# A change to a kernel

A Trainium2 kernel in raw Bass. Each change is traced through the code before it is run; then its result is given, and at the end why.

## The kernel

This version passes the check below. Parts that the changes do not touch are left out, as marked.

~~~python
from contextlib import ExitStack
# ... lines 2 to 7 stand in the diff
def vit_tower(
    nc: bass.Bass,
    x: bass.AP,
    cls_tok: bass.AP,
    W: bass.AP,
    b: bass.AP,
    cls_token: bass.AP,
    pos_embed: bass.AP,
    W_attn: bass.AP,
    b_attn: bass.AP,
    W_proj: bass.AP,
    b_proj: bass.AP,
    phi: bass.AP,
    ln_g: bass.AP,
    ln_b: bass.AP,
    w1: bass.AP,
    b1: bass.AP,
    w2: bass.AP,
    b2: bass.AP,
    out: bass.AP,
):
    B, IMG, _, CH = x.shape
    EMB, PD = W.shape
    PATCH = 16
    SIDE = IMG // PATCH
    NPATCH = SIDE * SIDE
    TOK = NPATCH + 2
    TT = TOK // 2
    HP = NPATCH // 2
    HI = SIDE // 2
    PX = PATCH * CH
    HEADS = 12
    WIN = 6
    HS = EMB // HEADS
    HG = 4
    GROUPS = HEADS // HG
    FC = 96
    NX, NPX, _ = phi.shape
    SLOTS = NX * NPX
    SJ = SLOTS // 128
    HID = w1.shape[2]
    HC = HID // 128
    ROWS = B * NPX
    RJ = ROWS // 128
    KC = PD // 128
    CAUS = 3 * TT
    SCALE = float(HS) ** -0.5
    NEG = -1.0e30
    EPS = 1e-5
    EPS_NORM = 1e-6
    assert TOK == 2 * TT and EMB == 2 * FC and SJ * 16 == 128 and RJ == 8 and B % 2 == 0 and NX % 2 == 0
    ctx = ExitStack()
    with ctx:
        def sb(name, shape, dtype=F32):
            return ctx.enter_context(nc.sbuf_tensor(name, shape, dtype))
        def sbp(phase, name, shape, dtype=F32):
            return phase.enter_context(nc.sbuf_tensor(name, shape, dtype))
        def sem(name):
            return ctx.enter_context(nc.semaphore(name))
        def wait_past(eng, signal, value):
            if not (isinstance(value, int) and value <= 0):
                eng.wait_ge(signal, value)
        ctx.enter_context(nc.allow_non_contiguous_dma(reason="small biases, transposed once"))
        xs_d = nc.dram_tensor("xs_scratch", (NX, B, NPX, EMB), F32, kind="Internal").ap()
        ys_d = nc.dram_tensor("ys_scratch", (NX, B, NPX, EMB), F32, kind="Internal").ap()
        ct_d = nc.dram_tensor("combine_scratch", (B, 128, SJ * TOK), F32, kind="Internal").ap()
        h2_d = nc.dram_tensor("residual_scratch", (B, TT, 2 * EMB), F32, kind="Internal").ap()
        ps = ctx.enter_context(nc.psum_tensor("ps", [128, 8, 512], F32))
        ident = sb("ident", [128, 128])
# ... lines 77 to 83 stand in the diff
        posb = sb("posb", [TT, 2, EMB])
        phiT = sb("phiT", [FC, 2, SJ, 128])
# ... lines 86 to 91 stand in the diff
        phase_a = ExitStack()
        ctx.enter_context(phase_a)
        xin = sbp(phase_a, "xin", [HP, 2, PD])
        xT = sbp(phase_a, "xT", [128, KC, TOK])
        h = sbp(phase_a, "h", [TT, 2, EMB])
        hb = sbp(phase_a, "hb", [TT, 2, EMB])
        st1 = sbp(phase_a, "st1", [TT, 2, 6])
        mv1 = sbp(phase_a, "mv1", [TT, 2, 2])
        ve1 = sbp(phase_a, "ve1", [TT, 2])
# ... lines 101 to 108 stand in the diff
        PT = sbp(phase_a, "PT", [TT, 3, HEADS, TT])
        rden = sbp(phase_a, "rden", [TT, 2, HEADS])
        on = sbp(phase_a, "on", [TT, 2, EMB])
        onT = sbp(phase_a, "onT", [FC, 2, TOK])
        h2 = sbp(phase_a, "h2", [TT, 2, EMB])
        st2 = sbp(phase_a, "st2", [TT, 2, 6])
        mv2 = sbp(phase_a, "mv2", [TT, 2, 2])
        ve2 = sbp(phase_a, "ve2", [TT, 2])
        rs2 = sbp(phase_a, "rs2", [TT, 2])
        xn2 = sbp(phase_a, "xn2", [TT, 2, EMB + 1])
        xn2T = sbp(phase_a, "xn2T", [FC, 2, TOK])
        LT = sbp(phase_a, "LT", [128, SJ, TOK])
        slot_max = sbp(phase_a, "slot_max", [128, SJ])
        tok_part = sbp(phase_a, "tok_part", [128, TOK])
        tok_max = sbp(phase_a, "tok_max", [TT, 2])
        tok_bc = sbp(phase_a, "tok_bc", [128, TOK])
        tok_diag = sbp(phase_a, "tok_diag", [TT, 2, TT])
        Td = sbp(phase_a, "Td", [128, SJ, TOK])
        CT = sbp(phase_a, "CT", [128, SJ, TOK])
        E = sbp(phase_a, "E", [TT, 2, SLOTS])
        rz = sbp(phase_a, "rz", [128, SJ])
        xs = sbp(phase_a, "xs", [128, SJ, EMB])
        DMA_LOADS = sem("setup_loaded")
        wraw = S[0:FC, :, :].rearrange("p a c -> p (a c)")[:, 0:2 * PD].rearrange("p (h f) -> p h f", h=2)
        wre = PT[0:FC, :, :, :].rearrange("p a b c -> p (a b c)")[:, 0:2 * PD].rearrange("p (h f) -> p h f", h=2)
        phin = LT[:, :, :].rearrange("p a c -> p (a c)")[:, 0:SJ * EMB].rearrange("p (j d) -> p j d", j=SJ)
        phisq = Td[:, :, :].rearrange("p a c -> p (a c)")[:, 0:SJ * EMB].rearrange("p (j d) -> p j d", j=SJ)
# ... lines 136 to 141 stand in the diff
        braw = E[0:NX, 0, EMB:2 * EMB]
        b1raw = E[0:NX, 1, 0:HID]
        s_memset = sem("setup_memset")
        s_ident = sem("setup_ident")
        s_maskset = sem("setup_maskset")
        s_reorder = sem("setup_reorder")
        s_phisq = sem("setup_phisq")
        s_par2 = sem("setup_parity2")
        s_par = sem("setup_parity")
        s_phisum = sem("setup_phisum")
        s_phieps = sem("setup_phieps")
        s_phipow = sem("setup_phipow")
        s_newton = sem("setup_newton")
        s_phin = sem("setup_phin")
        s_sT = sem("setup_transposed")
        s_sE = sem("setup_evacuated")
        s_posb = sem("setup_posb")
        N_LOADS = 0
        with nc.Block() as blk:
            loads = [
                (wraw, W.rearrange("(h p) f -> p h f", p=FC)),
                (watt[0:FC, :, :], W_attn.rearrange("(h p) f -> p h f", p=FC)),
                (watt[FC:FC + 1, 0, :], b_attn.unsqueeze(0)),
                (wproj[:, :, :], W_proj.rearrange("(h p) f -> p h f", p=FC)),
                (phin, phi.rearrange("n p d -> (n p) d").rearrange("(q j) d -> q j d", j=SJ)),
                (graw, ln_g), (braw, ln_b), (b1raw, b1),
                (bproj[:, :], b_proj.partition_broadcast(TT)),
                (posb[1:TT, 0, :], pos_embed[0, 0:TT - 1, :]),
                (posb[:, 1, :], pos_embed[0, TT - 1:TOK - 1, :]),
                (posadd[0:1, 0, :], cls_tok[0]),
                (posadd[1:2, 0, :], cls_token[0]),
                (posadd[2:TT, 0, :], b.partition_broadcast(TT - 2)),
                (posadd[:, 1, :], b.partition_broadcast(TT)),
            ]
            N_LOADS = len(loads)
            @blk.sync
            def _(sp):
                sp.wait_ge(s_memset, 1)
                for dst, src in loads:
                    sp.dma_start(dst, src).then_inc(DMA_LOADS, 16)
# ... lines 182 to 204 stand in the diff
                dve.memset(vaug[:, :, HEADS:, :], 0.0)
                dve.memset(xn2[:, :, :], 1.0)
                dve.memset(xn1T[FC:FC + 1, 0, :], 1.0)
# ... lines 208 to 214 stand in the diff
                for hh in range(2):
# ... lines 216 to 228 stand in the diff
                dve.tensor_scalar(phirs, ps[:, 0:4, 0:2 * EMB].rearrange("p k (j d) -> p k j d", j=2),
                                  EPS_NORM, None, ALU.add).then_inc(s_phieps, 1)
                dve.wait_ge(s_phipow, 1)
                dve.reciprocal(phihalf, phihalf).then_inc(s_newton, 1)
                dve.wait_ge(s_newton, 1)
                dve.tensor_tensor(phisq, phihalf, phihalf, ALU.mult).then_inc(s_newton, 1)
                dve.wait_ge(s_newton, 2)
                dve.scalar_tensor_tensor(out=phisq, in0=phisq, scalar=-0.5, in1=phirs, op0=ALU.mult,
                                         op1=ALU.mult).then_inc(s_newton, 1)
                dve.wait_ge(s_newton, 3)
                dve.scalar_tensor_tensor(out=phihalf, in0=phisq, scalar=1.5, in1=phihalf, op0=ALU.add,
                                         op1=ALU.mult).then_inc(s_newton, 1)
                dve.wait_ge(s_newton, 4)
                dve.tensor_tensor(phin, phin, phihalf, ALU.mult).then_inc(s_phin, 1)
                dve.wait_ge(s_sT, 1)
                dve.tensor_copy(WT[:, :, :], ps[:, 4:7, 0:2 * EMB].rearrange("p k (c e) -> p k c e", c=2)
                                ).then_inc(s_sE, 1)
                dve.wait_ge(s_sT, 2)
                dve.tensor_copy(gT[:, :, :], ps[0:FC, 7, 0:2 * NX].rearrange("p (c n) -> p c n", c=2))
                dve.tensor_copy(bT[:, :, :], ps[0:FC, 7, 2 * NX:4 * NX].rearrange("p (c n) -> p c n", c=2))
                dve.tensor_copy(b1T[:, :, :], ps[:, 7, 4 * NX:7 * NX].rearrange("p (c n) -> p c n", c=HC)
                                ).then_inc(s_sE, 1)
                dve.wait_ge(s_sT, 3)
                dve.tensor_copy(phiT[:, :, :, :], ps[0:FC, 0:4, :].rearrange("p k n -> p (k n)")
                                ).then_inc(s_sE, 1)
            @blk.scalar
            def _(act):
                act.wait_ge(s_phieps, 1)
                act.activation(phihalf, phirs, ACT.Sqrt).then_inc(s_phipow, 1)
            @blk.tensor
# ... lines 259 to 265 stand in the diff
                                          wre[:, hh, k * 128:(k + 1) * 128], ident[0:FC, 0:FC])
                mm.then_inc(s_sT, 1)
                for n, (src, parts, width) in enumerate(
                        [(graw[:, 0:FC], FC, 0), (graw[:, FC:], FC, 0), (braw[:, 0:FC], FC, 0), (braw[:, FC:], FC, 0)]
                        + [(b1raw[:, c * 128:(c + 1) * 128], 128, 0) for c in range(HC)]):
                    mm = pe.transpose(ps[0:parts, 7, n * NX:(n + 1) * NX], src, ident[0:NX, 0:NX])
                mm.then_inc(s_sT, 1)
                pe.wait_ge(s_par, 1)
                pe.wait_ge(s_phisq, 1)
                for k in range(4):
                    mm = pe.matmul(ps[:, k, 0:2 * EMB], parity, phisq[:, 2 * k:2 * k + 2, :],
                                   start=True, stop=True)
                mm.then_inc(s_phisum, 1)
                pe.wait_ge(s_phin, 1)
                pe.wait_ge(s_phieps, 1)
                for hh in range(2):
                    for j in range(SJ):
                        k = hh * SJ + j
                        mm = pe.transpose(ps[0:FC, k // 4, (k % 4) * 128:(k % 4 + 1) * 128],
                                          phin[:, j, hh * FC:(hh + 1) * FC], ident[:, :])
                mm.then_inc(s_sT, 1)
        x_loaded = sem("x_loaded")
        xT_ready = sem("xT_ready")
        xT_copied = sem("xT_copied")
        Z_ready = sem("Z_ready")
        h_ready = sem("h_ready")
        hb_ready = sem("hb_ready")
        st1_ready = sem("st1_ready")
        mv1_ready = sem("mv1_ready")
        ve1_ready = sem("ve1_ready")
        rs1_ready = sem("rs1_ready")
        xn1_ready = sem("xn1_ready")
# ... lines 298 to 306 stand in the diff
        S_masked = sem("S_masked")
        mx_ready = sem("mx_ready")
        S_shifted = sem("S_shifted")
        P_ready = sem("P_ready")
        PT_ready = sem("PT_ready")
        PT_copied = sem("PT_copied")
        O_ready = sem("O_ready")
        rden_ready = sem("rden_ready")
        on_ready = sem("on_ready")
        onT_ready = sem("onT_ready")
        onT_copied = sem("onT_copied")
        proj_ready = sem("proj_ready")
        h2_ready = sem("h2_ready")
        h2_stored = sem("h2_stored")
        st2_ready = sem("st2_ready")
        mv2_ready = sem("mv2_ready")
        ve2_ready = sem("ve2_ready")
        rs2_ready = sem("rs2_ready")
        xn2_ready = sem("xn2_ready")
        xn2T_ready = sem("xn2T_ready")
        xn2T_copied = sem("xn2T_copied")
        LT_ready = sem("LT_ready")
        LT_copied = sem("LT_copied")
        smax_ready = sem("smax_ready")
        tpart_ready = sem("tpart_ready")
        tpartT_ready = sem("tpartT_ready")
        tmax_ready = sem("tmax_ready")
        tdiag_ready = sem("tdiag_ready")
        tbc_ready = sem("tbc_ready")
        tbc_copied = sem("tbc_copied")
        U_ready = sem("U_ready")
        CT_ready = sem("CT_ready")
        CT_stored = sem("CT_stored")
        Td_ready = sem("Td_ready")
        TdT_ready = sem("TdT_ready")
        E_ready = sem("E_ready")
        Xs_ready = sem("Xs_ready")
        rz_ready = sem("rz_ready")
        xs_ready = sem("xs_ready")
# ... lines 346 to 354 stand in the diff
                pe.wait_ge(x_loaded, (i + 1) * (16 * SIDE))
                wait_past(pe, E_ready, i - 1)
                for k in range(KC):
                    for t in range(2):
                        mm = pe.transpose(ps[:, 3 + k // 2, (k % 2) * NPATCH + t * HP:(k % 2) * NPATCH + (t + 1) * HP],
                                          xin[:, t, k * 128:(k + 1) * 128], ident[0:HP, 0:HP])
                mm.then_inc(xT_ready, 1)
            @staticmethod
            def embed(pe, i):
                pe.wait_ge(xT_copied, i + 1)
                for t in range(2):
                    for k in range(KC):
                        mm = pe.matmul(ps[0:TT, 4, t * EMB:(t + 1) * EMB], xT[:, k, t * TT:(t + 1) * TT],
                                       WT[:, k, :], start=(k == 0), stop=(k == KC - 1))
                mm.then_inc(Z_ready, 1)
            @staticmethod
            def turn(pe, i, src, bank, ready, done):
                pe.wait_ge(ready, i + 1)
                for t in range(2):
                    for c in range(2):
                        mm = pe.transpose(ps[0:FC, bank, c * TOK + t * TT:c * TOK + (t + 1) * TT],
                                          src[:, t, c * FC:(c + 1) * FC], ident[0:TT, 0:TT])
                mm.then_inc(done, 1)
            @staticmethod
            def qk(pe, i, j):
                if j == 0:
                    pe.wait_ge(xn1T_copied, i + 1)
# ... lines 382 to 388 stand in the diff
            @staticmethod
            def v(pe, i):
                wait_past(pe, h2_ready, i)
                for t in range(2):
                    for c in range(2):
                        n = FC + 1 - c
                        mm = pe.matmul(ps[0:TT, 0, t * EMB:(t + 1) * EMB], xn1T[0:n, c, t * TT:(t + 1) * TT],
                                       watt[0:n, c, 2 * EMB:3 * EMB], start=(c == 0), stop=(c == 1))
                mm.then_inc(v_ready, 1)
# ... lines 398 to 413 stand in the diff
                pe.wait_ge(P_ready, i * GROUPS + j + 1)
                if j == 0:
                    pe.wait_ge(S_masked, (i + 1) * GROUPS * 2)
                elif j == 1:
                    pe.wait_ge(h_ready, embedded)
                else:
                    pe.wait_ge(PT_copied, i * GROUPS + j - 1)
                for c in range(3):
                    for g in range(HG):
                        mm = pe.transpose(ps[0:TT, 3 * (j % 2) + c, g * TT:(g + 1) * TT],
                                          S[:, HG * j + g, c * TT:(c + 1) * TT], ident[0:TT, 0:TT])
                mm.then_inc(PT_ready, 1)
            @staticmethod
            def weigh(pe, i, part):
                pe.wait_ge(PT_copied, i * GROUPS + 2 + part)
                W1 = HS + 1
                for n in (range(2 * HG), range(2 * HG, HEADS))[part]:
                    for t in range(2):
                        o = ps[0:TT, 3 + t, n * W1:(n + WIN) * W1]
                        for kt in range(t + 1):
                            mm = pe.matmul(o, PT[:, t + kt, n, :], vaug[:, kt, n:n + WIN, :],
                                           start=(kt == 0), stop=(kt == t))
                if part == 1:
                    mm.then_inc(O_ready, 1)
            @staticmethod
            def proj(pe, i):
                pe.wait_ge(onT_copied, i + 1)
                for t in range(2):
                    for c in range(2):
                        mm = pe.matmul(ps[0:TT, 0, t * EMB:(t + 1) * EMB], onT[:, c, t * TT:(t + 1) * TT],
                                       wproj[:, c, :], start=(c == 0), stop=(c == 1))
                mm.then_inc(proj_ready, 1)
        class act_att:
            @staticmethod
            def patches(act, i):
                act.wait_ge(xT_ready, i + 1)
                wait_past(act, Z_ready, i)
                for k in range(3):
                    cp = act.activation(xT[:, 2 * k:2 * k + 2, 2:TOK], seg(3 + k, NPATCH), ACT.Copy)
                cp.then_inc(xT_copied, 1)
            @staticmethod
            def turn(act, i, dst, bank, ready, done, free=None):
                act.wait_ge(ready, i + 1)
                if free is not None:
                    wait_past(act, free, i)
                act.activation(dst[0:FC, :, :], ps[0:FC, bank, 0:2 * TOK].rearrange("p (c t) -> p c t", c=2),
                               ACT.Copy).then_inc(done, 1)
            @staticmethod
# ... lines 462 to 471 stand in the diff
                s = S[:, HG * j:HG * (j + 1), :]
                act.activation(s, s, ACT.Exp).then_inc(P_ready, 1)
            @staticmethod
            def probs_turn(act, i, j):
                act.wait_ge(PT_ready, i * GROUPS + j + 1)
                if j == 0:
                    wait_past(act, O_ready, i)
                act.activation(PT[:, :, HG * j:HG * (j + 1), :].rearrange("p c g t -> p c (g t)"),
                               ps[0:TT, 3 * (j % 2):3 * (j % 2) + 3, 0:HG * TT],
                               ACT.Copy).then_inc(PT_copied, 1)
        def layernorm_stats(dve, i, src, st, mv, src_ready, st_ready, mv_ready):
            dve.wait_ge(src_ready, i + 1)
            for t in range(2):
                s_ = dve.bn_stats(st[:, t, :], src[:, t, :])
            s_.then_inc(st_ready, 1)
            dve.wait_ge(st_ready, i + 1)
            dve.memset(spare[:, :], 0.0)
            for t in range(2):
                s_ = dve.bn_aggr(mv[:, t, :], st[:, t, :])
            s_.then_inc(mv_ready, 1)
        class dve_att:
            @staticmethod
            def embed(dve, i):
                dve.wait_ge(Z_ready, i + 1)
                wait_past(dve, hb_ready, i)
                dve.tensor_tensor(h[:, :, :], ps[0:TT, 4, 0:2 * EMB].rearrange("p (t e) -> p t e", t=2),
                                  posb[:, :, :], ALU.add).then_inc(h_ready, 1)
                layernorm_stats(dve, i, h, st1, mv1, h_ready, st1_ready, mv1_ready)
            @staticmethod
            def norm1(dve, i):
                dve.wait_ge(rs1_ready, i + 1)
                wait_past(dve, xn1T_ready, i)
                for t in range(2):
                    s_ = dve.tensor_scalar(xn1[:, t, :], h[:, t, :], mv1[:, t, 0:1], rs1[:, t:t + 1],
                                           ALU.subtract, ALU.mult)
# ... lines 507 to 517 stand in the diff
                                ps[0:TT, 0, 0:2 * EMB].rearrange("p (t n r) -> p t n r", t=2, r=HS)
                                ).then_inc(v_copied, 1)
            @staticmethod
            def softmax(dve, i, j):
                n = i * GROUPS + j + 1
                s = S[:, HG * j:HG * (j + 1), :]
                dve.wait_ge(S_ready, n)
                wait_past(dve, PT_ready, i * GROUPS)
                dve.scalar_tensor_tensor(out=s[:, :, 0:TT],
                                         in0=ps[0:TT, 0, 0:HG * TT].rearrange("p (g t) -> p g t", g=HG),
                                         scalar=SCALE, in1=mask[:, 0:TT].unsqueeze(1).broadcast_to([TT, HG, TT]),
                                         op0=ALU.mult, op1=ALU.add).then_inc(S_masked, 1)
                dve.scalar_tensor_tensor(out=s[:, :, TT:],
                                         in0=ps[0:TT, 1:3, :].rearrange("p b (g t) -> p (b g) t", g=2)[:, :, 0:TOK],
                                         scalar=SCALE, in1=mask[:, TT:].unsqueeze(1).broadcast_to([TT, HG, TOK]),
                                         op0=ALU.mult, op1=ALU.add).then_inc(S_masked, 1)
                dve.wait_ge(S_masked, 2 * n)
                for t in range(2):
                    m = dve.tensor_reduce(mx[:, t, HG * j:HG * (j + 1)], s[:, :, t * TT:(2 * t + 1) * TT], AX.X,
                                          ALU.max)
                m.then_inc(mx_ready, 1)
                dve.wait_ge(mx_ready, n)
                for t in range(2):
                    w = (t + 1) * TT
                    sh = dve.tensor_tensor(s[:, :, t * TT:t * TT + w], s[:, :, t * TT:t * TT + w],
                                           mx[:, t, HG * j:HG * (j + 1)].unsqueeze(2).broadcast_to([TT, HG, w]),
                                           ALU.subtract)
                sh.then_inc(S_shifted, 1)
            @staticmethod
            def weigh(dve, i):
                dve.wait_ge(O_ready, i + 1)
                o = ps[0:TT, 3:5, 0:HEADS * (HS + 1)].rearrange("p t (n r) -> p t n r", n=HEADS)
                dve.reciprocal(rden[:, :, :], o[:, :, :, HS]).then_inc(rden_ready, 1)
                dve.wait_ge(rden_ready, i + 1)
                wait_past(dve, onT_ready, i)
                for t in range(2):
                    m = dve.tensor_tensor(on[:, t, :].rearrange("p (n r) -> p n r", r=HS), o[:, t, :, 0:HS],
                                          rden[:, t, :].unsqueeze(2).broadcast_to([TT, HEADS, HS]), ALU.mult)
                m.then_inc(on_ready, 1)
            @staticmethod
            def resid(dve, i):
                dve.wait_ge(proj_ready, i + 1)
                dve.wait_ge(hb_ready, i + 1)
                wait_past(dve, h2_stored, i * 16)
                dve.tensor_tensor(h2[:, :, :], ps[0:TT, 0, 0:2 * EMB].rearrange("p (t e) -> p t e", t=2),
                                  hb[:, :, :], ALU.add).then_inc(h2_ready, 1)
                layernorm_stats(dve, i, h2, st2, mv2, h2_ready, st2_ready, mv2_ready)
            @staticmethod
            def norm2(dve, i):
                dve.wait_ge(rs2_ready, i + 1)
                wait_past(dve, Xs_ready, i * 4)
                for t in range(2):
                    s_ = dve.tensor_scalar(xn2[:, t, 0:EMB], h2[:, t, :], mv2[:, t, 0:1], rs2[:, t:t + 1],
                                           ALU.subtract, ALU.mult)
                s_.then_inc(xn2_ready, 1)
        def pool_rstd(pool, i, mv, ve, rs, mv_ready, ve_ready, rs_ready, reader):
            pool.wait_ge(mv_ready, i + 1)
            pool.tensor_tensor(ve[:, :], mv[:, :, 1], eps_ln[0:TT, 0:2], ALU.add).then_inc(ve_ready, 1)
            pool.wait_ge(ve_ready, i + 1)
            wait_past(pool, reader, i)
            pool.tensor_tensor(rs[:, :], ve[:, :], minus_half[0:TT, 0:2], ALU.pow).then_inc(rs_ready, 1)
        class pe_moe:
            @staticmethod
            def logits(pe, i, k):
                if k == 0:
                    pe.wait_ge(xn2T_copied, i + 1)
                if k == 2:
                    wait_past(pe, xs_ready, i * 4)
                for j in (2 * k, 2 * k + 1):
                    for c in range(2):
                        mm = pe.matmul(ps[:, 4 + k, (j % 2) * TOK:(j % 2 + 1) * TOK], phiT[:, c, j, :],
                                       xn2T[:, c, :], start=(c == 0), stop=(c == 1))
                mm.then_inc(LT_ready, 1)
            @staticmethod
            def tokmax_turn(pe, i):
                pe.wait_ge(tpart_ready, i + 1)
                for t in range(2):
                    mm = pe.transpose(ps[0:TT, 5, t * 128:(t + 1) * 128], tok_part[:, t * TT:(t + 1) * TT],
                                      ident[:, :])
                mm.then_inc(tpartT_ready, 1)
            @staticmethod
            def tokmax_spread(pe, i):
                pe.wait_ge(tdiag_ready, i + 1)
                for t in range(2):
                    mm = pe.matmul(ps[:, 5, 256 + t * TT:256 + (t + 1) * TT], ones[:, :], tok_diag[:, t, :],
                                   start=True, stop=True)
                mm.then_inc(tbc_ready, 1)
            @staticmethod
            def shifted_turn(pe, i):
                pe.wait_ge(Td_ready, 2 * (i + 1))
                pe.wait_ge(LT_copied, (i + 1) * 4)
                for t in range(2):
                    for j in range(SJ):
                        mm = pe.transpose(ps[0:TT, 4 + 2 * t + j // 4, (j % 4) * 128:(j % 4 + 1) * 128],
                                          Td[:, j, t * TT:(t + 1) * TT], ident[:, :])
# ... lines 613 to 625 left out
        class act_moe:
            @staticmethod
            def logits(act, i, k):
# ... lines 629 to 632 left out
                act.activation(LT[:, 2 * k:2 * k + 2, :], seg(4 + k), ACT.Copy).then_inc(LT_copied, 1)
            @staticmethod
            def spread(act, i):
                act.wait_ge(tbc_ready, i + 1)
                wait_past(act, U_ready, i)
                act.activation(tok_bc[:, :], ps[:, 5, 256:256 + TOK], ACT.Copy).then_inc(tbc_copied, 1)
# ... lines 639 to 648 left out
        class dve_moe:
            @staticmethod
            def slotmax(dve, i, half):
                js = slice(half * SJ // 2, (half + 1) * SJ // 2)
                dve.wait_ge(LT_copied, i * 4 + 2 * (half + 1))
                dve.tensor_reduce(slot_max[:, js], LT[:, js, :], AX.X, ALU.max).then_inc(smax_ready, 1)
            @staticmethod
            def shift(dve, i, half):
# ... lines 657 to 659 left out
                dve.tensor_tensor(Td[:, js, :], LT[:, js, :],
                                  slot_max[:, js].unsqueeze(2).broadcast_to([128, SJ // 2, TOK]),
                                  ALU.subtract).then_inc(Td_ready, 1)
            @staticmethod
            def tokpart(dve, i):
                wait_past(dve, tpartT_ready, i)
                dve.tensor_reduce(tok_part[:, :], LT[:, :, :].rearrange("p j t -> p t j"), AX.X,
                                  ALU.max).then_inc(tpart_ready, 1)
            @staticmethod
            def tokmax(dve, i):
                dve.wait_ge(tpartT_ready, i + 1)
                dve.tensor_reduce(tok_max[:, :], ps[0:TT, 5, 0:256].rearrange("p (t n) -> p t n", t=2), AX.X,
                                  ALU.max).then_inc(tmax_ready, 1)
                dve.wait_ge(tmax_ready, i + 1)
                for t in range(2):
                    d = dve.tensor_scalar(tok_diag[:, t, :], ident[0:TT, 0:TT], tok_max[:, t:t + 1], None,
                                          ALU.mult)
                d.then_inc(tdiag_ready, 1)
            @staticmethod
            def dispatch(dve, i, k):
# ... lines 680 to 682 left out
                dve.reciprocal(rz[:, 2 * k:2 * k + 2], o[:, :, EMB]).then_inc(rz_ready, 1)
# ... lines 684 to 686 left out
                dve.tensor_tensor(xs[:, 2 * k:2 * k + 2, :], o[:, :, 0:EMB],
                                  rz[:, 2 * k:2 * k + 2].unsqueeze(2).broadcast_to([128, 2, EMB]),
                                  ALU.mult).then_inc(xs_ready, 1)
        def load_x(sp, i):
            for r in range(SIDE):
# ... lines 692 to 694 left out
                dst = xin[p0:p0 + SIDE, r // HI, :].rearrange("p (a f) -> p a f", a=PATCH)
                sp.dma_start(dst, src).then_inc(x_loaded, 16)
# ... lines 697 to 699 left out
        ACT_ORDER = ["m.dturn", "a.s0", "e.patches", "a.s1", "a.s2", "a.p0", "a.p1", "a.p2",
                     "m.spread", "e.turn1", "a.turno", "m.combine", "a.turn2", "e.qk", "l.0", "l.1", "l.2", "l.3"]
        DVE_ORDER = ["m.slot0", "m.shift0", "m.slot1", "m.shift1", "a.s0", "a.s1", "a.s2", "e.embed", "m.x0", "m.x1",
                     "e.norm1", "m.tokpart", "m.tokmax", "a.weigh", "m.x2", "m.x3", "a.proj", "a.turn2", "e.kv"]
        def run_pe(pe, i, parts):
            for s in PE_ORDER:
                if s[0] not in parts:
# ... lines 707 to 713 left out
                elif s in ("e.q0", "e.q1", "e.q2"):
                    pe_att.qk(pe, i + 1, int(s[3]))
# ... lines 716 to 719 left out
                elif s in ("a.p0", "a.p1", "a.p2"):
                    pe_att.probs_turn(pe, i, int(s[3]), i + 2 if "e" in parts else B)
# ... lines 722 to 740 left out
        def run_act(act, i, parts):
            for s in ACT_ORDER:
                if s[0] not in parts:
# ... lines 744 to 749 left out
                elif s == "e.qk":
                    act_att.qk(act, i + 1)
# ... lines 752 to 769 left out
        def run_dve(dve, i, parts):
            for s in DVE_ORDER:
                if s[0] not in parts:
# ... lines 773 to 797 left out
        def pool_combine(pool, i):
# ... lines 799 to 801 left out
            pool.tensor_tensor(CT[:, :, :], LT[:, :, :],
                               tok_bc[:, :].unsqueeze(1).broadcast_to([128, SJ, TOK]),
                               ALU.subtract).then_inc(U_ready, 1)
        def run_pool(pool, i, parts):
            if "e" in parts:
                pool_rstd(pool, i + 1, mv1, ve1, rs1, mv1_ready, ve1_ready, rs1_ready, xn1_ready)
            if "m" in parts:
                pool_combine(pool, i - 1)
            if "a" in parts:
                pool_rstd(pool, i, mv2, ve2, rs2, mv2_ready, ve2_ready, rs2_ready, xn2_ready)
            if "e" in parts:
                wait_past(pool, h2_ready, i + 1)
                pool.tensor_tensor(hb[:, :, :], h[:, :, :],
                                   bproj[:, :].unsqueeze(1).broadcast_to([TT, 2, EMB]),
                                   ALU.add).then_inc(hb_ready, 1)
        def run_sp(sp, i, parts, load=True):
# ... lines 818 to 820 left out
            if "m" in parts:
# ... lines 822 to 826 left out
            if "a" in parts:
# ... lines 828 to 864 left out
        phase_a.close()
# ... lines 866 to 916 left out
        def expert_pre_dve(dve, n, u, k):
# ... lines 918 to 932 left out
            for t in range(RJ):
                s_ = dve.tensor_scalar(ehn[:, t, :], ein[u][:, t, :], emv[:, t, 0:1], ers[:, t:t + 1],
                                       ALU.subtract, ALU.mult)
            s_.then_inc(ehn_ready, 1)
        def expert_pre_pe(pe, n):
            pe.wait_ge(ehn_ready, n + 1)
            wait_past(pe, ehT_copied, n * 4)
            for c in range(2):
                for hh in range(2):
                    for t in range(4):
                        mm = pe.transpose(ps[0:FC, 2 * c + hh, t * 128:(t + 1) * 128],
                                          ehn[:, 4 * hh + t, c * FC:(c + 1) * FC], ident[:, :])
                    mm.then_inc(ehT_ready, 1)
        def expert_pre_act(act, n, u):
            act.wait_ge(col_ready, n + 1)
            wait_past(act, H_ready, n * NH)
            for c in range(2):
                for hh in range(2):
                    act.wait_ge(ehT_ready, n * 4 + 2 * c + hh + 1)
                    act.activation(ehT[:, c, hh * 512:(hh + 1) * 512], ps[0:FC, 2 * c + hh, :], ACT.Identity,
# ... lines 953 to 985 left out
        def expert_dve(dve, n, u):
            wait_past(dve, ys_stored, n * 16)
            for m in range(4):
                dve.wait_ge(Y_ready, n * 4 + m + 1)
                dve.tensor_tensor(ys[:, 2 * m:2 * m + 2, :],
                                  ps[:, 6 + m % 2, 0:2 * EMB].rearrange("p (t e) -> p t e", t=2),
                                  eb2[u][:, :].unsqueeze(1).broadcast_to([128, 2, EMB]),
                                  ALU.add).then_inc(Y_copied, 1)
        with nc.Block() as blk:
# ... lines 995 to 1053 left out
            def _(pool):
                with pool.Fori(0, NX) as n:
                    pool.wait_ge(emv_ready, n + 1)
                    pool.tensor_tensor(eve[:, :], emv[:, :, 1], eps_ln[:, :], ALU.add).then_inc(eve_ready, 1)
# ... lines 1058 to 1062 left out
        cct = [sb(f"cct{u}", [128, SJ, TOK]) for u in range(NB)]
        cys = [sb(f"cys{u}", [128, SJ, YW]) for u in range(NB)]
        ch2 = [sb(f"ch2_{u}", [TT, 2, EMB]) for u in range(NB)]
        cout = [sb(f"cout{u}", [TT, 2, EMB]) for u in range(NB)]
        crd = [sb(f"crd{u}", [TT, 2]) for u in range(NB)]
# ... lines 1068 to 1090 left out
        def comb_dve(dve, i, u, k):
# ... lines 1092 to 1097 left out
            for t in range(2):
                o = dve.scalar_tensor_tensor(out=cout[u][:, t, :], in0=ps[0:TT, u, t * YW:t * YW + EMB],
                                             scalar=crd[u][:, t:t + 1], in1=ch2[u][:, t, :],
                                             op0=ALU.mult, op1=ALU.add)
# ... lines 1102 to 1140 left out
def kernel(**inputs):
# ... lines 1142 to 1151 left out
    for i, (shape, dtype) in enumerate(_OUTS):
# ... lines 1153 to 1158 left out
~~~

## The check

Each version is built for the chip and then run in the instruction-level simulator with its race detector on. The run must end, and the outputs must be finite and agree with the reference within bounds. A version can fail by a data race, a semaphore race, a deadlock, NaN or inf, wrong values, a read of memory that it has not written, or a refusal by the build. The simulator fills memory that was never written with NaN and refuses most reads of bytes that still belong to an earlier tile.

## Change 1, to the kernel above

~~~diff
--- before.py
+++ after.py
@@ -2,6 +2,7 @@
 import concourse.bass as bass
 from concourse import mybir
 F32 = mybir.dt.float32
+F32R = mybir.dt.float32r
 ALU = mybir.AluOpType
 ACT = mybir.ActivationFunctionType
 AX = mybir.AxisListType
@@ -77,7 +78,7 @@
         ones = sb("ones", [TT, 128])
         mask = sb("mask", [TT, CAUS])
         WT = sb("WT", [128, KC, EMB])
-        wqk = sb("wqk", [FC + 1, 2, 2, GROUPS, HG, 32])
+        wqk = sb("wqk", [FC + 1, 2, 2, HEADS, 2 * HS])
         watt = sb("watt", [FC + 1, 2, 3 * EMB])
         wproj = sb("wproj", [FC, 2, EMB])
         bproj = sb("bproj", [TT, EMB])
@@ -86,6 +87,7 @@
         minus_half = sb("minus_half", [128, RJ])
         eps_ln = sb("eps_ln", [128, RJ])
         spare = sb("spare", [128, 1])
+        minus_rest = sb("minus_rest", [128, 1])
         gT = sb("gT", [FC, 2, NX])
         bT = sb("bT", [FC, 2, NX])
         b1T = sb("b1T", [128, HC, NX])
@@ -101,8 +103,10 @@
         rs1 = sbp(phase_a, "rs1", [TT, 2])
         xn1 = sbp(phase_a, "xn1", [TT, 2, EMB])
         xn1T = sbp(phase_a, "xn1T", [FC + 1, 2, TOK])
-        qT = sbp(phase_a, "qT", [128, GROUPS, TOK])
-        kT = sbp(phase_a, "kT", [128, GROUPS, HG, TOK])
+        q_high = sbp(phase_a, "q_high", [128, GROUPS, TOK], F32R)
+        qT = sbp(phase_a, "qT", [128, GROUPS, TOK], F32R)
+        k_high = sbp(phase_a, "k_high", [128, GROUPS, HG, TOK], F32R)
+        k_rest = sbp(phase_a, "k_rest", [128, GROUPS, HG, TOK], F32R)
         vaug = sbp(phase_a, "vaug", [TT, 2, HEADS + WIN - 1, HS + 1])
         S = sbp(phase_a, "S", [TT, HEADS, CAUS])
         mx = sbp(phase_a, "mx", [TT, 2, HEADS])
@@ -136,6 +140,7 @@
         phirs = CT[:, :, :].rearrange("p a c -> p (a c)")[:, 0:SJ * EMB].rearrange("p (j d) -> p j d", j=SJ)
         phihalf = xs[:, :, :]
         parity2 = rz[:, 0:2]
+        row_rest = rz[:, 2:3]
         parity = tok_part[:, 0:128]
         posadd = xn1[:, :, :]
         graw = E[0:NX, 0, 0:EMB]
@@ -182,23 +187,23 @@
             @blk.gpsimd
             def _(pool):
                 pool.memset(posb[:, :, :], 0.0).then_inc(s_memset, 1)
-                pool.memset(kT[:, :, :, :], 0.0).then_inc(s_memset, 1)
+                pool.memset(k_high[:, :, :, :], 0.0).then_inc(s_memset, 1)
+                pool.memset(k_rest[:, :, :, :], 0.0).then_inc(s_memset, 1)
                 pool.memset(ident[:, :], 0.0).then_inc(s_memset, 1)
-                pool.wait_ge(s_memset, 3)
+                pool.wait_ge(s_memset, 4)
                 pool.affine_select(out=ident[:, :], in_=ident[:, :], compare_op=ALU.not_equal, fill=1.0,
                                    base=0, pattern=[[-1, 128]], channel_multiplier=1).then_inc(s_ident, 1)
                 pool.memset(ones[:, :], 1.0).then_inc(s_memset, 1)
                 pool.memset(minus_half[:, :], -0.5).then_inc(s_memset, 1)
                 pool.memset(eps_ln[:, :], EPS).then_inc(s_memset, 1)
                 pool.memset(mask[:, :], 0.0).then_inc(s_memset, 1)
-                pool.wait_ge(s_memset, 7)
+                pool.wait_ge(s_memset, 8)
                 for c in (0, 2):
                     m = mask[:, c * TT:(c + 1) * TT]
                     pool.affine_select(out=m, in_=m, compare_op=ALU.is_ge, fill=NEG, base=0,
                                        pattern=[[-1, TT]], channel_multiplier=1).then_inc(s_maskset, 1)
             @blk.vector
             def _(dve):
-                dve.memset(wqk[:, :, :, :, :, :], 0.0).then_inc(s_reorder, 1)
                 for k in range(KC):
                     dve.memset(xT[:, k, 0:2], 0.0)
                 dve.memset(vaug[:, :, 0:HEADS, :], 1.0)
@@ -208,7 +213,10 @@
                 dve.wait_ge(s_ident, 1)
                 dve.tensor_reduce(parity2, ident[:, :].rearrange("p (a c) -> p c a", c=2), AX.X,
                                   ALU.add).then_inc(s_par2, 1)
-                dve.wait_ge(s_par2, 1)
+                dve.tensor_reduce(row_rest, ident[:, :].rearrange("p (s u r) -> p s u r", s=4, u=2)[:, :, 1, :],
+                                  AX.XY, ALU.add).then_inc(s_par2, 1)
+                dve.wait_ge(s_par2, 2)
+                dve.tensor_scalar(minus_rest[:, :], row_rest, -1.0, None, ALU.mult)
                 dve.tensor_copy(parity.rearrange("p (a c) -> p a c", c=2),
                                 parity2.unsqueeze(1).broadcast_to([128, 64, 2])).then_inc(s_par, 1)
                 dve.wait_ge(DMA_LOADS, 16 * N_LOADS)
@@ -216,13 +224,14 @@
                     dve.tensor_copy(wre[:, hh, :].rearrange("p (a b c) -> p a b c", a=PATCH, b=PATCH),
                                     wraw[:, hh, :].rearrange("p (c a b) -> p a b c", a=PATCH, b=PATCH)
                                     ).then_inc(s_reorder, 1)
-                dve.wait_ge(s_reorder, 1)
                 for hh in range(2):
                     for qk in range(2):
-                        parts = FC + 1 - hh
-                        dve.tensor_copy(wqk[0:parts, hh, qk, :, :, 0:HS],
-                                        watt[0:parts, hh, qk * EMB:(qk + 1) * EMB].rearrange(
-                                            "p (j g r) -> p j g r", j=GROUPS, g=HG)).then_inc(s_reorder, 1)
+                        for u in range(2):
+                            parts = FC + 1 - hh
+                            dve.tensor_scalar(wqk[0:parts, hh, qk, :, u * HS:(u + 1) * HS],
+                                              watt[0:parts, hh, qk * EMB:(qk + 1) * EMB].rearrange(
+                                                  "p (n r) -> p n r", r=HS),
+                                              -1.0 if (qk, u) == (0, 1) else 1.0, None, ALU.mult)
                 dve.tensor_tensor(posb[:, :, :], posb[:, :, :], posadd, ALU.add).then_inc(s_posb, 1)
                 dve.tensor_tensor(phisq, phin, phin, ALU.mult).then_inc(s_phisq, 1)
                 dve.wait_ge(s_phisum, 1)
@@ -259,7 +268,7 @@
             def _(pe):
                 pe.wait_ge(DMA_LOADS, 16 * N_LOADS)
                 pe.wait_ge(s_ident, 1)
-                pe.wait_ge(s_reorder, 3)
+                pe.wait_ge(s_reorder, 2)
                 for k in range(KC):
                     for hh in range(2):
                         mm = pe.transpose(ps[:, 4 + k // 2, (k % 2) * EMB + hh * FC:(k % 2) * EMB + (hh + 1) * FC],
@@ -298,9 +307,10 @@
         xn1T_ready = sem("xn1T_ready")
         xn1T_copied = sem("xn1T_copied")
         qk_ready = sem("qk_ready")
-        q_copied = sem("q_copied")
-        kact_copied = sem("kact_copied")
-        kdve_copied = sem("kdve_copied")
+        q_high_ready = sem("q_high_ready")
+        q_split = sem("q_split")
+        k_high_ready = sem("k_high_ready")
+        k_split = sem("k_split")
         v_ready = sem("v_ready")
         v_copied = sem("v_copied")
         S_ready = sem("S_ready")
@@ -346,9 +356,8 @@
         xs_stored = sem("xs_stored")
         def seg(bank, width=TOK):
             return ps[:, bank, 0:2 * width].rearrange("p (c t) -> p c t", c=2)
-        def copy_keys(copy, g, *how):
-            return copy(kT[32 * g:32 * (g + 1), :, g, :],
-                        ps[32 * g:32 * (g + 1), 1:1 + GROUPS, TOK:2 * TOK], *how)
+        def head_keys(dst, g):
+            return dst[32 * g:32 * (g + 1), :, g, :]
         class pe_att:
             @staticmethod
             def patches(pe, i):
@@ -382,7 +391,7 @@
                 for qk in range(2):
                     for c in range(2):
                         n = FC + 1 - c
-                        mm = pe.matmul(ps[:, 1 + j, qk * TOK:(qk + 1) * TOK], wqk[0:n, c, qk, j, :, :],
+                        mm = pe.matmul(ps[:, 1 + j, qk * TOK:(qk + 1) * TOK], wqk[0:n, c, qk, HG * j:HG * (j + 1), :],
                                        xn1T[0:n, c, :], start=(c == 0), stop=(c == 1))
                 if j == GROUPS - 1:
                     mm.then_inc(qk_ready, 1)
@@ -398,16 +407,18 @@
             @staticmethod
             def scores(pe, i, j):
                 if j == 0:
-                    pe.wait_ge(q_copied, i + 1)
-                    pe.wait_ge(kact_copied, i + 1)
-                    pe.wait_ge(kdve_copied, i + 1)
+                    pe.wait_ge(q_split, i + 1)
+                    pe.wait_ge(k_split, i + 1)
                     pe.wait_ge(v_copied, i + 1)
                 else:
                     pe.wait_ge(S_masked, (i * GROUPS + j) * 2)
-                pe.matmul(ps[0:TT, 0, 0:HG * TT], qT[:, j, 0:TT], kT[:, j, :, 0:TT], start=True, stop=True)
-                for g in range(0, HG, 2):
-                    mm = pe.matmul(ps[0:TT, 1 + g // 2, :].rearrange("p (g t) -> p g t", g=2)[:, :, 0:TOK],
-                                   qT[:, j, TT:TOK], kT[:, j, g:g + 2, :], start=True, stop=True)
+                for k, keys in enumerate((k_high, k_rest)):
+                    pe.matmul(ps[0:TT, 0, 0:HG * TT], qT[:, j, 0:TT], keys[:, j, :, 0:TT],
+                              start=(k == 0), stop=(k == 1))
+                for k, keys in enumerate((k_high, k_rest)):
+                    for g in range(0, HG, 2):
+                        mm = pe.matmul(ps[0:TT, 1 + g // 2, :].rearrange("p (g t) -> p g t", g=2)[:, :, 0:TOK],
+                                       qT[:, j, TT:TOK], keys[:, j, g:g + 2, :], start=(k == 0), stop=(k == 1))
                 mm.then_inc(S_ready, 1)
             @staticmethod
             def probs_turn(pe, i, j, embedded):
@@ -462,10 +473,10 @@
             def qk(act, i):
                 act.wait_ge(qk_ready, i + 1)
                 wait_past(act, S_ready, i * GROUPS)
-                act.activation(qT[:, :, :], ps[:, 1:1 + GROUPS, 0:TOK], ACT.Copy).then_inc(q_copied, 1)
-                for g in range(2):
-                    cp = copy_keys(act.activation, g, ACT.Copy)
-                cp.then_inc(kact_copied, 1)
+                act.activation(q_high[:, :, :], ps[:, 1:1 + GROUPS, 0:TOK], ACT.Copy).then_inc(q_high_ready, 1)
+                for g in range(HG):
+                    act.activation(head_keys(k_high, g), ps[32 * g:32 * (g + 1), 1:1 + GROUPS, TOK:2 * TOK],
+                                   ACT.Copy).then_inc(k_high_ready, 1)
             @staticmethod
             def probs(act, i, j):
                 act.wait_ge(S_shifted, i * GROUPS + j + 1)
@@ -507,11 +518,17 @@
                 s_.then_inc(xn1_ready, 1)
             @staticmethod
             def kv(dve, i):
-                dve.wait_ge(q_copied, i + 1)
                 wait_past(dve, S_ready, i * GROUPS)
-                for g in range(2, HG):
-                    cp = copy_keys(dve.tensor_copy, g)
-                cp.then_inc(kdve_copied, 1)
+                dve.wait_ge(q_high_ready, i + 1)
+                dve.scalar_tensor_tensor(out=qT[:, :, :], in0=ps[:, 1:1 + GROUPS, 0:TOK],
+                                         scalar=minus_rest[:, 0:1], in1=q_high[:, :, :],
+                                         op0=ALU.mult, op1=ALU.add).then_inc(q_split, 1)
+                for g in range(HG):
+                    dve.wait_ge(k_high_ready, i * HG + g + 1)
+                    sp_ = dve.tensor_tensor(head_keys(k_rest, g),
+                                            ps[32 * g:32 * (g + 1), 1:1 + GROUPS, TOK:2 * TOK],
+                                            head_keys(k_high, g), ALU.subtract)
+                sp_.then_inc(k_split, 1)
                 dve.wait_ge(v_ready, i + 1)
                 wait_past(dve, O_ready, i)
                 dve.tensor_copy(vaug[:, :, 0:HEADS, 0:HS],
~~~

### Trace

1. The hunks in order.
- Names: `F32R` is added. `wqk` becomes `[FC+1,2,2,HEADS,2*HS]`, `minus_rest` `[128,1]` is new. `qT` becomes F32R; `kT` is replaced by `k_high` and `k_rest`; `q_high` is new. `row_rest` is a view of `rz[:,2:3]`.
- Pool setup: two key memsets instead of one; waits on `s_memset` go 3→4 and 7→8. The `wqk` memset is removed.
- DVE setup: `row_rest`, `minus_rest`, `s_par2` 1→2; eight `tensor_scalar` fills of `wqk`; `s_reorder` loses its other increments, and the PE wait goes 3→2.
- Semaphores: `q_copied`, `kact_copied`, `kdve_copied` give way to `q_high_ready`, `q_split`, `k_high_ready`, `k_split`.
- PE: `qk` slices `wqk` by heads; `scores` runs two accumulated passes into banks 0 to 2.
- ACT `qk` and DVE `kv`: both read PSUM banks 1 to 3.

2. Setup counts. Pool increments `s_memset` for `posb`, `k_high`, `k_rest`, `ident`: 4, matching `wait_ge(s_memset, 4)`. Then `ones`, `minus_half`, `eps_ln`, `mask` make 8, matching the second wait. The SP wait for 1 still covers `posb`, the first memset; this relation is as before. `s_reorder` is now incremented only by the two `wre` copies, so the PE wait of 2 means both are done. The removed `wait_ge(s_reorder, 1)` protected the removed memset only. Closed.

3. Does `wqk` hold any unwritten byte that is read? HS = 192/12 = 16, so 2*HS = 32. For `hh`=0, 97 partitions are written; for `hh`=1, 96. The loops over `qk` and `u` fill all 32 columns of all 12 heads. The matmul reads `wqk[0:n, c, ...]` with n = 97 for c=0 and 96 for c=1. The sole unwritten row, partition 96 of c=1, is never read. The slice `HG*j:HG*(j+1)` gives 4*32 = 128 columns, filling the 128 output partitions. The source `watt` is read after the `DMA_LOADS` wait. Closed.

4. `minus_rest`. The identity row p viewed as (s 4, u 2, r 16), taken at u=1, sums to 1 when (p//16) is odd. The reduction takes [128,4,16] over XY to one column. `wait_ge(s_par2, 2)` follows both reduces, both of which increment, so `row_rest` is complete before it is scaled. `row_rest` is column 2 of `rz` and `parity2` columns 0 and 1, so they do not overlap. `minus_rest` carries no increment, but its reader is in a later Block, just as `vaug` memsets without increment are read later. Closed.

5. Arithmetic. In PSUM the q rows of a head are q (16) and -q (16); k rows are k and k. `q_high` gives qh and -qh. `qT` = ps*minus_rest + q_high: the first half is 0*q + qh = qh, the second (-1)(-q) - qh = q - qh. Against `k_high` (kh, kh) plus `k_rest` (k-kh twice), the sum is (qh + q - qh)(kh + k - kh) = qk to rounding. The factor SCALE is unchanged. Values are right.

6. `scores` accumulation. Bank 0: k=0 has start, k=1 has stop. For the causal second half, g=0 targets bank 1 and g=2 bank 2, each started at k=0 and added to at k=1. No two open groups share a bank, so no `first_mm` clears another's bits. Off-block rows of `k_high` and `k_rest` are zero from Pool and are never rewritten outside `head_keys`. Closed. Whether an F32R memset, or an innermost run of TT elements in an F32R matmul, meets a build rule is something the Trainium skill does not say.

7. WAR on the new buffers, for image i. ACT overwrites `q_high` and `k_high` after `wait_past(act, S_ready, i * GROUPS)`. Those scores waited for `q_split` and `k_split` of the previous image, after DVE had finished its reads. DVE overwrites `qT` and `k_rest` after the same `S_ready` value. PE's next writes of banks 1 and 2 follow `q_split` and `k_split`; `k_split` implies all four `k_high_ready`, hence ACT's PSUM reads. Closed. Semaphore counts: ACT raises `k_high_ready` by 4 per image, and DVE waits i*4+1 to i*4+4, from one in-order producer. No ambiguity.

8. Engine legality. The `qT` op has one PSUM input, one SBUF input and a pointer scalar at partition 0; `k_rest` has one PSUM input and one SBUF input at the same partition 32g. Neither takes two PSUM tensors, nor two SBUF inputs in different quadrants. Growth is about one `q_high` and one `k_rest`: with TOK at most 256 (bank 5 holds 256+TOK columns), at most 3*256*4 + 12*256*4 = 15360 bytes. The unprinted input sizes leave the total unformed.

9. PSUM access by ACT and DVE at one time. ACT issues `q_high` from `ps[:, 1:1 + GROUPS, 0:TOK]`, incrementing `q_high_ready`, and goes straight on to `k_high` with g=0, reading `ps[0:32, 1:4, TOK:2*TOK]`, then g=1, 2, 3 on partitions 32 to 127. No wait stands between them. DVE waits only `dve.wait_ge(q_high_ready, i + 1)` and then reads `ps[:, 1:1 + GROUPS, 0:TOK]` on all 128 partitions for `qT`. Does anything order that read against ACT's key reads? The first `k_high_ready` wait comes after the `qT` instruction on DVE, and ACT waits on nothing from DVE. So they are unordered.

10. Do they share a bank and quadrant? Yes: banks 1 to 3, every quadrant; only columns differ (0:TOK against TOK:2*TOK). The Trainium skill's PSUM page says two engines on one bank and quadrant at once raise `PSUM_COLLISION`, reads against reads included and disjoint columns included. In the earlier code, DVE waited `q_copied`, then read partitions 64 to 127 while ACT read 0 to 63: quadrants stayed apart. The change drops that separation for `qT`.

11. Is the same fault in the `k_rest` loop? With g, DVE reads quadrant g after ACT's g copy; ACT is then on g+1 or later, different quadrants. That loop is clean. Only `qT` collides, on each image: ACT starts g=0 right after the copy that releases DVE, so the overlap is nearly certain.

12. Weighing. Counts, coverage, arithmetic, WAR order and accumulation all close. The one fault met in the printed lines is the unordered ACT and DVE access to banks 1 to 3 in the same quadrants, first met at image 0. The remaining doubts are whether the detector counts two reads as a conflict, and the F32R build rules of step 6. The forecast is a PSUM bank conflict reported as a data race.

Verdict before the run: it fails with a data race (chance of passing: 27 in 100).

### Result

The version was refused by the build.

~~~text
AssertionError: memset: ap has dtype dt.float32r, which MEMSET cannot write (the compiler back end fails NEFF generation with NCC_IXCG864, an ISA check); memset a float32 bitcast of the access pattern instead, ap.bitcast(dt.float32), which fills it with the constant's float32 bits (a float32r matmul truncates the low 12 mantissa bits of whatever the tile holds)
  line 1172, in kernel: vit_tower(nc, *args)
  line 187, in vit_tower: @blk.gpsimd
  line 190, in _: pool.memset(k_high[:, :, :, :], 0.0).then_inc(s_memset, 1)
~~~

## Trying a fix

The message says that MEMSET cannot write an operand of dtype float32r, and line 190 of the failing version is `pool.memset(k_high[:, :, :, :], 0.0)`. The change replaced the float32 `kT` by `k_high` and `k_rest`, both declared F32R, so the memset took a refused dtype; step 6 left this open. The next line, for `k_rest`, has the same slip. The zeros must stay, since scores read off-block rows that `head_keys` never writes. A repair must write the same bytes through a float32 view at the memsets, so the matmul operands remain float32r. The build stopped before the fault of steps 9 to 11 could show; it is mended too, by making DVE wait for all HG increments of `k_high_ready` before its first PSUM read.

~~~diff
--- before.py
+++ after.py
@@ -188,6 +188,6 @@
             def _(pool):
                 pool.memset(posb[:, :, :], 0.0).then_inc(s_memset, 1)
-                pool.memset(k_high[:, :, :, :], 0.0).then_inc(s_memset, 1)
-                pool.memset(k_rest[:, :, :, :], 0.0).then_inc(s_memset, 1)
+                pool.memset(k_high[:, :, :, :].bitcast(F32), 0.0).then_inc(s_memset, 1)
+                pool.memset(k_rest[:, :, :, :].bitcast(F32), 0.0).then_inc(s_memset, 1)
                 pool.memset(ident[:, :], 0.0).then_inc(s_memset, 1)
                 pool.wait_ge(s_memset, 4)
@@ -521,9 +521,9 @@
                 wait_past(dve, S_ready, i * GROUPS)
                 dve.wait_ge(q_high_ready, i + 1)
+                dve.wait_ge(k_high_ready, (i + 1) * HG)
                 dve.scalar_tensor_tensor(out=qT[:, :, :], in0=ps[:, 1:1 + GROUPS, 0:TOK],
                                          scalar=minus_rest[:, 0:1], in1=q_high[:, :, :],
                                          op0=ALU.mult, op1=ALU.add).then_inc(q_split, 1)
                 for g in range(HG):
-                    dve.wait_ge(k_high_ready, i * HG + g + 1)
                     sp_ = dve.tensor_tensor(head_keys(k_rest, g),
                                             ps[32 * g:32 * (g + 1), 1:1 + GROUPS, TOK:2 * TOK],
~~~

Zero has the same bits in both dtypes, and the `s_memset` counts stay 4 and 8. The moved wait asks for the four increments that ACT makes per image without waiting on DVE, so it adds no cycle and parts the two engines on banks 1 to 3. What remains is whether the float32r matmuls accept their innermost runs of TT elements, and whether the split is precise enough. These open points keep the chance moderate. Chance of passing: 66 in 100.

The patched version was refused by the build.

~~~text
DOES NOT COMPILE: (Matmult: I-454)Source Kernel "kernel:"File "kernel.py",line 416 [INTERNAL_ERROR] [NCC_IXCG864] ISA check failed
 6# 0x000055B0DE2A859B in bin/walrus_driver
[cut]
~~~

### A second try, on top of the first

The first fault is gone: the memsets pass, and code generation now refuses another instruction that it hid. The message, cut at its end, names Matmult I-454 at line 416 and no field. Counted from the hunk headers, line 416 is the bank 0 `pe.matmul` of `scores`, which reads `keys[:, j, :, 0:TT]`. `SIDE` is `2 * HI`, so NPATCH is a multiple of four and TT, half of NPATCH + 2, is odd. Each innermost moving run is thus odd, now under F32R; the matmuls for banks 1 and 2 have runs of TOK, which is even. The likely rule is an even innermost run. A repair must stream TT + 1 keys per head, space the bank 0 output alike, and let `softmax` drop the extra column. That keeps F32R and both split passes.

~~~diff
--- before.py
+++ after.py
@@ -414,5 +414,5 @@
                     pe.wait_ge(S_masked, (i * GROUPS + j) * 2)
                 for k, keys in enumerate((k_high, k_rest)):
-                    pe.matmul(ps[0:TT, 0, 0:HG * TT], qT[:, j, 0:TT], keys[:, j, :, 0:TT],
+                    pe.matmul(ps[0:TT, 0, 0:HG * (TT + 1)], qT[:, j, 0:TT], keys[:, j, :, 0:TT + 1],
                               start=(k == 0), stop=(k == 1))
                 for k, keys in enumerate((k_high, k_rest)):
@@ -542,5 +542,6 @@
                 wait_past(dve, PT_ready, i * GROUPS)
                 dve.scalar_tensor_tensor(out=s[:, :, 0:TT],
-                                         in0=ps[0:TT, 0, 0:HG * TT].rearrange("p (g t) -> p g t", g=HG),
+                                         in0=ps[0:TT, 0, 0:HG * (TT + 1)].rearrange(
+                                             "p (g t) -> p g t", g=HG)[:, :, 0:TT],
                                          scalar=SCALE, in1=mask[:, 0:TT].unsqueeze(1).broadcast_to([TT, HG, TT]),
                                          op0=ALU.mult, op1=ALU.add).then_inc(S_masked, 1)
~~~

Each run becomes TT + 1, an even count. Key TT exists and is written, and its scores land in columns that `softmax` skips. Banks 1 and 2 hold two runs of TOK each, so TT is at most 127 and HG * (TT + 1) fits in 512 columns. No wait or count changes. The main risk is that the rule concerns the stationary operand, whose TT columns stay odd and in one slice start at an odd offset; precision is also untested. Chance of passing: 70 in 100.

The patched version passed the check.

The run confirms that the build takes the widened bank 0 matmuls and that the values agree; the patched version was not run on a chip. It cures the refusal and keeps both float32r passes, at the price of one unused key column per head. The stationary operand kept its odd count, so that doubt fell away. The added `k_high_ready` wait was never tested alone; it also holds back the `k_rest` loop, which had no fault. A wait on `q_split` before ACT's key copies could part the engines instead.

## Why change 1 failed

Two build rules decide the case. The first comes from the assertion's text: MEMSET may not write float32r. The replaced `kT` took the default `dtype=F32`, which kept its memset legal. The float32 bits of 0.0 are zero under either dtype, so the off-block keys still contribute nothing. The DVE writes of `qT` and `k_rest` in `kv` need no bitcast and build in the patched version.

The second rule is drawn from the runs, since the compiler's ISA check names no field. A float32r matmul is refused when its innermost moving run is odd and accepted when that run and its spacing in the output are made even, with nothing else in that matmul changed. The output of the refused matmul was one contiguous run of `HG * TT` columns, an even count already, so the odd run was on the moving side. Before the change the operands of `scores` were float32, and the same odd run was in the version that passes.

On a chip. The build refuses this version, so no program exists and nothing reaches a chip.

The trace in hindsight. Step 12 went wrong: it called the PSUM overlap the one fault met in the printed lines and forecast a data race, while the build refused two printed instructions in turn. Step 6 stopped short: it named both, an F32R memset and an innermost run of TT elements, but closed neither, and step 12 carried them only as remaining doubts. Step 2 counted the `s_memset` increments of the same lines without setting the dtype of each operand beside the instruction. The parity of TT follows from the printed sizes and could have been worked out in step 6; a refusal by the build also comes before any race.

The hazard of steps 9 and 10 follows from the printed code and the Trainium skill's PSUM page, but no run reached it: the build refused the version that has it, and both patched versions have the wait that removes it. Whether the check would have reported it stays open. Step 11's "nearly certain" overlap was not shown.

To carry over. When a change gives a tile the dtype float32r, check each instruction that touches it: a memset needs a float32 bitcast, and a matmul that streams it should have innermost runs of even length, so work out the parity of each run from the sizes.
